# A change to a kernel

A Trainium2 kernel in raw Bass for eight cores. Each change is traced through the code before it is run; then its result is given, and at the end why.

## The inputs

From the reference program:

~~~python
kernel_name = 'mk_hybrid_d2_jaxref_r8_0025a0'
~~~

The reference program's inputs, by name, type and shape, before any split over the cores:

~~~text
L0_attn_a_x: float32 [4, 512, 128]
L0_attn_a_Wq: float32 [128, 128]
L0_attn_a_bq: float32 [128]
L0_attn_a_Wk: float32 [128, 128]
L0_attn_a_bk: float32 [128]
L0_attn_a_Wv: float32 [128, 128]
L0_attn_a_bv: float32 [128]
L0_attn_a_Wo: float32 [128, 128]
L0_attn_a_bo: float32 [128]
L0_attn_b_w_cq: float32 [128, 96]
L0_attn_b_g_qnorm: float32 [96]
L0_attn_b_w_dq_nope: float32 [96, 512]
L0_attn_b_w_dq_rope: float32 [96, 1024]
L0_attn_b_w_ckv: float32 [128, 32]
L0_attn_b_g_kvnorm: float32 [32]
L0_attn_b_w_dk_nope: float32 [32, 512]
L0_attn_b_w_dv: float32 [32, 512]
L0_attn_b_w_krope: float32 [128, 64]
L0_attn_b_w_imp: float32 [128, 1]
L0_attn_b_w_selk: float32 [128, 1536]
L0_attn_b_w_selv: float32 [128, 512]
L0_attn_b_w_wink: float32 [128, 1536]
L0_attn_b_w_winv: float32 [128, 512]
L0_attn_b_w_gate: float32 [128, 3]
L0_attn_b_w_proj: float32 [512, 128]
L0_ffn_n1_w: float32 [128]
L0_ffn_n2_w: float32 [128]
L0_ffn_wq: float32 [128, 128]
L0_ffn_wk: float32 [128, 128]
L0_ffn_wv: float32 [128, 128]
L0_ffn_wo: float32 [128, 128]
L0_ffn_qn_w: float32 [8]
L0_ffn_kn_w: float32 [8]
L0_ffn_gate_w: float32 [4, 128]
L0_ffn_e0_up: float32 [256, 128]
L0_ffn_e0_down: float32 [128, 256]
L0_ffn_e1_w1: float32 [256, 128]
L0_ffn_e1_w2: float32 [256, 128]
L0_ffn_e1_down: float32 [128, 256]
L0_ffn_e2_l1: float32 [256, 128]
L0_ffn_e2_l2: float32 [256, 256]
L0_ffn_e2_l3: float32 [256, 256]
L0_ffn_e2_l4: float32 [128, 256]
L0_ffn_e3_down: float32 [128, 128]
L0_ffn_e3_up: float32 [256, 128]
L0_ffn_e3_out: float32 [128, 256]
L1_attn_a_Wq: float32 [128, 128]
L1_attn_a_bq: float32 [128]
L1_attn_a_Wk: float32 [128, 128]
L1_attn_a_bk: float32 [128]
L1_attn_a_Wv: float32 [128, 128]
L1_attn_a_bv: float32 [128]
L1_attn_a_Wbeta: float32 [128, 128]
L1_attn_a_bbeta: float32 [128]
L1_attn_a_Walpha: float32 [128, 128]
L1_attn_a_balpha: float32 [128]
L1_attn_b_w_qkv: float32 [128, 3072]
L1_attn_b_w_gates: float32 [128, 16]
L1_attn_b_w_out: float32 [1024, 128]
L1_ffn_weight: float32 [128, 128]
L1_ffn_bias: float32 [128]
~~~

## The kernel

This version passes the check below. Parts that the changes do not touch are left out, as marked.

~~~python
from contextlib import ExitStack
import numpy as np
from concourse import mybir
F32 = mybir.dt.float32
BF16 = mybir.dt.bfloat16
ALU = mybir.AluOpType
ACT = mybir.ActivationFunctionType
AX = mybir.AxisListType
P = 128
BATCH, SEQ, D = 4, 512, 128
CORES = 8
NT = SEQ // P
NG = 4
# ... lines 14 to 82 left out
def linear_attention(nc, m, x, weights, tables):
# ... lines 84 to 87 left out
    with ExitStack() as ctx:
        s, used = sems(nc, ctx, "lin", LN_SEMS + "consts swapped x_in tables_in rest_in wqkv_in rows_in ones q_clear k_clear v_clear "
                       "proj low exps high phi vcopy turned laid "
                       "scores masked state_sum state numden numden_out den_turned den_eps rden rden_wide spread normed "
                       "out_sum residual")
        with nc.Block() as block:
# ... lines 94 to 109 left out
            def _(pe):
# ... lines 111 to 126 left out
                def turn(g):
                    for k, pad in enumerate((m.Kp, m.Qp)):
# ... lines 129 to 135 left out
                        mm.then_inc(s["turned"], 1)
# ... lines 137 to 181 left out
                        turn(g + 2)
                    if g + 2 == NG:
                        pe.wait_ge(s["laid"], 2 * NG)
                        for t in range(NT):
                            pe.matmul(m.ps[7][:, t * P:(t + 1) * P], m.ones[0:1, 0:P],
                                      m.w["a_brow"][:, 384:512], start=(t == 0), stop=False,
                                      skip_group_check=True)
                    values(g)
                pe.wait_ge(m.other_weights, 16)
                project(pe, m, s, m.ps[7], m.w["a_wo"], started=True)
            @block.scalar
            def _(act):
                act.wait_ge(s["ones"], 1)
                warm(act, m, ACT.Sqrt)
                ln_scalar(act, m, s)
                warm(act, m, ACT.Exp)
                ln_copy(act, m, s, 0)
                act.wait_ge(s["v_clear"], 4)
                for t in range(NT):
                    act.wait_ge(s["low"], t + 1)
                    act.activation(m.B1[:, t, :], m.B1[:, t, :], ACT.Exp).then_inc(s["exps"], 1)
                    act.wait_ge(s["high"], t + 1)
                    act.copy(m.Vp[:, t, :, 0:8], heads8(m.ps[1 + t][:, 256:384])).then_inc(s["vcopy"], 1)
                def lay(g):
                    act.wait_ge(s["turned"], 2 * g + 1)
                    act.copy(keys_of(g), m.ps[6][:]).then_inc(s["laid"], 1)
                    act.wait_ge(s["turned"], 2 * g + 2)
                    act.copy(m.QTall[:, g, :], m.ps[7][:]).then_inc(s["laid"], 1)
                lay(0)
                lay(1)
                for g in range(NG):
                    if g + 2 < NG:
                        lay(g + 2)
                    take_numden(act, m, s, g, turned_first=g == NG - 1)
            @block.vector
            def _(dve):
                dve.memset(m.ones[:], 1.0).then_inc(s["ones"], 1)
                dve.memset(m.Qp[:], 0.0).then_inc(s["q_clear"], 1)
                dve.wait_ge(s["x_in"], 16)
                ln_vector(dve, m, s)
                dve.wait_ge(s["q_clear"], 1)
                dve.wait_ge(s["k_clear"], 1)
                dve.wait_ge(s["tables_in"], 16)
                def phi(t):
                    dve.wait_ge(s["exps"], t + 1)
                    dve.wait_ge(s["high"], t + 1)
                    for k, pad in enumerate((m.Qp, m.Kp)):
                        r = slice(P * k, P * k + P)
                        dve.tensor_tensor(pad[:, t, :, 0:8], heads8(m.B1[:, t, r]),
                                          heads8(m.B2[:, t, r]), ALU.add).then_inc(s["phi"], 1)
                for t in range(NT):
                    dve.wait_ge(s["proj"], t + 1)
                    dve.tensor_scalar(m.B1[:, t, :], m.ps[1 + t][:, 0:256], 0.0, None,
                                      ALU.min).then_inc(s["low"], 1)
                    dve.tensor_scalar(m.B2[:, t, :], m.ps[1 + t][:, 0:256], 0.0, None,
                                      ALU.max).then_inc(s["high"], 1)
                    if t:
                        phi(t - 1)
                phi(NT - 1)
                def masks(g):
                    if g >= 2:
                        dve.wait_ge(s["numden"], g - 1)
                    dve.wait_ge(s["state_sum"], g + 1)
                    dve.tensor_tensor(m.S[:, g % 2, :, :],
                                      m.ps[4][:, 0:3 * P].rearrange("p (c n) -> p c n", c=3),
                                      m.t["block"].unsqueeze(1).to_broadcast([P, 3, P]), ALU.mult
                                      ).then_inc(s["state"], 1)
                    dve.wait_ge(s["scores"], g + 1)
                    for j in range(4):
                        dve.tensor_tensor(weights_of(g, j).rearrange("p (c i) -> p c i", c=NT),
                                          m.ps[j][:].rearrange("p (c i) -> p c i", c=NT),
                                          m.t["upto"].unsqueeze(1).to_broadcast([P, NT, P]),
                                          ALU.mult).then_inc(s["masked"], 1)
                masks(0)
                masks(1)
                for g in range(NG):
                    invert(dve, m, s, g, 1e-6, from_bank=g == NG - 1)
                    if g + 2 < NG:
                        masks(g + 2)
                    if g + 1 == NG:
                        widen(dve, m, s, g)
                    turn_back(dve, m, s, g)
                dve.wait_ge(s["numden_out"], NG)
                scale_nums(dve, m, s, NG - 1)
                dve.wait_ge(s["out_sum"], 1)
                dve.tensor_tensor(flat(m.X), flat(m.X), m.ps[7][:], ALU.add).then_inc(s["residual"], 1)
            @block.gpsimd
            def _(pool):
                pool.memset(m.Kp[:], 0.0).then_inc(s["k_clear"], 1)
                pool.memset(m.Vp[:, :, :, 0:8], 0.0).then_inc(s["v_clear"], 1)
                pool.memset(m.Vp[:, :, :, 8:9], 1.0).then_inc(s["v_clear"], 1)
                pool.memset(m.Vp[:, :, :, 9:32], 0.0).then_inc(s["v_clear"], 1)
                pool.memset(m.NM[:], 0.0).then_inc(s["v_clear"], 1)
                pool.wait_ge(s["tables_in"], 16)
                pool.tensor_copy(m.identb[:], m.t["ident"]).then_inc(s["consts"], 1)
                pool.tensor_copy(m.mask_qk[:], m.t["mask_qk"]).then_inc(s["consts"], 1)
                pool.tensor_copy(m.mask_kq[:], m.t["mask_kq"])
                for g in range(NG - 1):
                    widen(pool, m, s, g)
                    scale_nums(pool, m, s, g)
        retire(m, ctx, used)
def flat(x):
    return x[:].rearrange("p t d -> p (t d)")
def heads8(x):
    return x.rearrange("p (h d) -> p h d", d=8)
def tile4(padded, t, g):
    return padded[:, t, 4 * g:4 * g + 4, :].rearrange("p h d -> p (h d)")
def take_numden(act, m, s, g, turned_first=False):
    if turned_first:
# ... lines 291 to 303 stand in the diff
        dens = small
    dve.reciprocal(small, dens).then_inc(s["rden"], 1)
def widen(engine, m, s, g):
    engine.wait_ge(s["rden"], g + 1)
    engine.tensor_copy(m.A[:].rearrange("p (n r) -> p n r", r=32), m.g16b[:].unsqueeze(2).to_broadcast([P, 16, 32])
# ... lines 309 to 318 stand in the diff
    act.activation(m.scratch[:, place:place + 1], m.ones[:, 0:1], func)
def keep_warm(pe, m, bank, times):
    for _ in range(times):
        pe.matmul(bank[:, 0:P], m.ident, m.X[:, 0, :], start=True, stop=True)
def project(pe, m, s, bank, weights, started=False):
    for g in range(NG):
        pe.wait_ge(s["normed"], g + 1)
        for t in range(NT):
            mm = pe.matmul(bank[:, t * P:(t + 1) * P], m.Aall[:, g, t * P:(t + 1) * P],
                           weights[:, g * P:(g + 1) * P], start=(g == 0 and t == 0 and not started),
                           stop=(g == NG - 1), skip_group_check=True)
    mm.then_inc(s["out_sum"], 1)
WIDTH = [SEQ - t * P for t in range(NT)]
UNITS = [[(0, 0)], [(1, 0), (3, 384)], [(2, 0)]]
UNIT_AT = [0, 512, 1024]
KEYS_AT = [0, 512, 1024, 512 + 384]
HEAD_COLS = 1280
def unit_cols(u):
    return sum(WIDTH[kt] for kt, _ in UNITS[u])
RMS_SEMS = "sq_sum sq_mean sq_std sq_rstd h_ready h_turned h_laid "
FFN_EPS = 1.1920929e-07
def rms_scalar_sum(act, m, s, after=None):
    for t in range(NT):
        if after:
            act.wait_ge(s[after], t + 1)
        act.activation(m.B1[:, t, 0:P], m.Y[:, t, :], ACT.Square, accum_out=m.sq[:, t:t + 1]
                       ).then_inc(s["sq_sum"], 1)
def rms_scalar_root(act, m, s):
    act.wait_ge(s["sq_mean"], 1)
    act.activation(m.std[:], m.var[:], ACT.Sqrt).then_inc(s["sq_std"], 1)
def rms_vector(dve, m, s):
    dve.wait_ge(s["sq_sum"], NT)
    dve.tensor_scalar(m.var[:], m.sq[:], 1.0 / D, FFN_EPS, ALU.mult, ALU.add).then_inc(s["sq_mean"], 1)
    dve.wait_ge(s["sq_std"], 1)
    dve.reciprocal(m.rstd[:], m.std[:]).then_inc(s["sq_rstd"], 1)
    dve.wait_ge(s["sq_rstd"], 1)
    for t in range(NT):
        dve.tensor_scalar(m.H[:, t, :], m.Y[:, t, :], m.rstd[:, t:t + 1], None, ALU.mult
                          ).then_inc(s["h_ready"], 1)
def rms_tensor(pe, m, s, bank):
    for t in range(NT):
        pe.wait_ge(s["h_ready"], t + 1)
        pe.transpose(m.ps[bank][:, t * P:(t + 1) * P], m.H[:, t, :], m.ident).then_inc(s["h_turned"], 1)
def rms_lay(act, m, s, bank, weight):
    act.wait_ge(s["h_turned"], NT)
    act.activation(m.YT[:], m.ps[bank][:], ACT.Copy, scale=weight).then_inc(s["h_laid"], 1)
PART_COLS, MAX_COL = 64, 32
FIRST_PAIRS = 4
HEAD_PAIRS = 8
MAX_UNITS = [[(0, 0), (2, 128)], [(3, 0)], [(1, 0)]]
def q_slots(q):
    return (q[:, :, 0:24].rearrange("p n (r d) -> p n r d", d=8),
            q[:, :, 40:56].rearrange("p n (r d) -> p n r d", d=8), q[:, :, 24:32])
def k_slots(k):
    return (k[:, :, 8:56].rearrange("p n (r s) -> p n r s", s=16)[:, :, :, 0:8],
            k[:, :, 0:64].rearrange("p n (r s) -> p n r s", s=32)[:, :, :, 16:24], k[:, :, 0:8])
def pair_items():
    early = [("max", pair, u) for pair in (0, 1) for u in range(3)]
    for pair in range(HEAD_PAIRS):
        for u in range(3):
            early.append(("score", pair, u))
            if pair + 2 < HEAD_PAIRS:
                early.append(("max", pair + 2, u))
    return early
PAIR_ITEMS = pair_items()
PAIR_ITEM_AT = {item: n for n, item in enumerate(PAIR_ITEMS)}
def pair_turns():
    order = [("k", 0), ("q", 0), ("k", 1), ("q", 1), ("k", 2), ("max", 0), ("q", 2)]
    for pair in range(HEAD_PAIRS - 1):
        order += [("k", pair + 3)] if pair + 3 < HEAD_PAIRS else []
        order += [("max", pair + 1)]
        order += [("q", pair + 3)] if pair + 3 < HEAD_PAIRS else []
    return order
TURNS = pair_turns()
TURN_AT = {turn: i for i, turn in enumerate(TURNS)}
TURN_BANK = [4 + i % 2 if i < 13 else 4 for i in range(len(TURNS))]
TURN_BEFORE = [max([k for k in range(i) if TURN_BANK[k] == TURN_BANK[i]], default=None) for i in range(len(TURNS))]
LAID = ["laid_by_vector" if what == "q" and pair > 2 else "laid" for what, pair in TURNS]
LAID_COUNT = [LAID[:i + 1].count(LAID[i]) for i in range(len(TURNS))]
def wait_laid(pe, s, i):
# ... lines 399 to 402 left out
def ffn_attention(nc, m):
    q_parts, k_parts = (x[:].rearrange("p t h d -> p (t h d)").bitcast(BF16).rearrange("p (n c) -> p n c", c=PART_COLS)
                        for x in (m.Qp, m.Kp))
    wide = m.Q[:].rearrange("p n c -> p (n c)").bitcast(BF16).rearrange("p (n c) -> p n c", c=SEQ)
    queries, keys = m.QB, wide
    flat_b = [b[:].rearrange("p t c -> p (t c)") for b in (m.B1, m.B2)]
# ... lines 409 to 416 left out
    with ExitStack() as ctx:
        s, used = sems(nc, ctx, "fat", "ln_stats ln_aggr ln_var ln_norms ln_std ln_rstd h_ready h_turned h_laid y_ready "
                       "proj squared vcopy head_sum head_mean head_std head_rstd qk_weight normed_qk weighted cleared "
                       "hi_q hi_k rest_q rest_k mid_q mid_k split turned laid laid_by_vector max_scores maxed "
                       "scores probs cut numden numden_out den_turned rden rden_wide spread normed out_sum residual")
        with nc.Block() as block:
# ... lines 423 to 449 left out
            def _(pe):
# ... lines 451 to 456 left out
                def turn(what, pair):
# ... lines 458 to 468 left out
                    mm.then_inc(s["turned"], 1)
# ... lines 470 to 495 left out
                def second(pair, u):
# ... lines 497 to 500 left out
                    for n, (kt, at) in enumerate(UNITS[u]):
                        for h in range(2):
                            r = slice(64 * h, 64 * h + 64)
                            mm = pe.matmul(banks[:, h, at:at + WIDTH[kt]], keys[r, pair, kt * P:(kt + 1) * P],
                                           queries[r, pair, kt * P:SEQ], start=(n == 0), stop=True, skip_group_check=True)
                    mm.then_inc(s["scores"], 1)
                def values(g, tiles):
                    if g:
                        pe.wait_ge(s["numden_out"], g)
                    for kt in tiles:
                        pe.wait_ge(s["cut"], 4 * (2 * g + 1) + (1, 2, 4, 3)[kt])
                        for n in range(4 * g, 4 * g + 4):
                            mm = pe.matmul(m.ps[5][32 * (n % 4):32 * (n % 4) + 32, kt * P:SEQ], m.Vp[:, kt, n, :],
# ... lines 514 to 555 left out
            def _(act):
# ... lines 557 to 571 left out
                def lay(what, pair):
                    i = TURN_AT[what, pair]
                    act.wait_ge(s["turned"], i + 1)
# ... lines 575 to 617 left out
            def _(dve):
# ... lines 619 to 643 left out
                                      ).then_inc(s["head_mean"], 1)
                def norm_heads(half):
                    r = slice(64 * half, 64 * half + 64)
                    dve.wait_ge(s["head_std"], half + 1)
                    dve.reciprocal(flat(m.hsum)[:, r], m.hstd[:, r]).then_inc(s["head_rstd"], 1)
                    dve.wait_ge(s["head_rstd"], half + 1)
                    for t in (2 * half, 2 * half + 1):
                        dve.wait_ge(s["vcopy"], t + 1)
                        dve.tensor_tensor(qk[:, :, t, :, :],
                                          m.ps[1 + t][:, 0:256].rearrange("p (n j d) -> p n j d", j=2, d=8),
                                          m.hsum[:, t, :].rearrange("p (n j) -> p n j", j=2).unsqueeze(3)
                                          .to_broadcast([P, 16, 2, 8]), ALU.mult).then_inc(s["normed_qk"], 1)
                head_sums(0)
                norm_heads(0)
                head_sums(1)
                norm_heads(1)
                dve.wait_ge(s["normed_qk"], NT)
                dve.wait_ge(s["qk_weight"], 1)
                dve.wait_ge(s["cleared"], 3)
                def split(n, part):
                    hi_q, _, _ = q_slots(q_parts[:, part, :])
                    rows = part.stop - part.start
                    q = qk_flat[:, 0, part, :]
                    dve.tensor_tensor(q, q, m.g16[:, 0:8].unsqueeze(1).to_broadcast([P, rows, 8]), ALU.mult
                                      ).then_inc(s["weighted"], 1)
                    dve.wait_ge(s["weighted"], n + 1)
                    dve.tensor_copy(hi_q, q.unsqueeze(2).to_broadcast([P, rows, 3, 8])).then_inc(s["hi_q"], 1)
                    dve.wait_ge(s["hi_q"], n + 1)
                    dve.tensor_tensor(rest[:, 0, part, :], q, q_parts[:, part, 8:16], ALU.subtract
                                      ).then_inc(s["rest_q"], 1)
                def split_keys(n, part):
                    dve.wait_ge(s["hi_k"], n + 1)
                    dve.tensor_tensor(rest[:, 1, part, :], qk_flat[:, 1, part, :], k_parts[:, part, 8:16],
                                      ALU.subtract).then_inc(s["rest_k"], 1)
                def split_low(n, part):
                    _, _, lo_q = q_slots(q_parts[:, part, :])
                    _, _, lo_k = k_slots(k_parts[:, part, :])
                    dve.wait_ge(s["mid_q"], n + 1)
                    dve.wait_ge(s["rest_q"], n + 1)
                    dve.tensor_tensor(lo_q, rest[:, 0, part, :], q_parts[:, part, 48:56], ALU.subtract
                                      ).then_inc(s["split"], 1)
                    dve.wait_ge(s["mid_k"], n + 1)
                    dve.wait_ge(s["rest_k"], n + 1)
                    dve.tensor_tensor(lo_k, rest[:, 1, part, :], k_parts[:, part, 48:56], ALU.subtract
                                      ).then_inc(s["split"], 1)
                def largest(pair, u):
                    dve.wait_ge(s["max_scores"], 3 * pair + u + 1)
                    for i, at in MAX_UNITS[u]:
                        dve.tensor_reduce(q_parts[:, 8 * pair + 2 * i:8 * pair + 2 * i + 2, MAX_COL:MAX_COL + 1],
                                          pair_banks(m, ("max", pair, u))[:, :, at:at + (i + 1) * P], AX.X, ALU.max,
                                          negate=True).then_inc(s["maxed"], 1)
                def lay_queries(pair):
                    i = TURN_AT["q", pair]
                    dve.wait_ge(s["turned"], i + 1)
                    dve.tensor_copy(queries[:, pair, :], m.ps[TURN_BANK[i]]).then_inc(s[LAID[i]], 1)
                split(0, sets[0])
                split_keys(0, sets[0])
                split_low(0, sets[0])
                split(1, sets[1])
                for u in range(3):
                    largest(0, u)
                split_keys(1, sets[1])
                for u in range(3):
                    largest(1, u)
                split_low(1, sets[1])
                for pair in range(HEAD_PAIRS):
                    ahead, new = pair + 2 < HEAD_PAIRS, pair + 3 < HEAD_PAIRS
                    if ahead:
                        largest(pair + 2, 0)
                        largest(pair + 2, 1)
                    if new:
                        lay_queries(pair + 3)
                    if ahead:
                        largest(pair + 2, 2)
                    if pair in (3, 5, 7):
                        invert(dve, m, s, (pair - 3) // 2)
                    if pair in (4, 6):
                        turn_back(dve, m, s, (pair - 4) // 2)
                turn_back(dve, m, s, NG - 2)
                invert(dve, m, s, NG - 1, from_bank=True)
                widen(dve, m, s, NG - 1)
                turn_back(dve, m, s, NG - 1)
                dve.wait_ge(s["numden_out"], NG)
                scale_nums(dve, m, s, NG - 1)
                dve.wait_ge(s["out_sum"], 1)
                dve.wait_ge(s["y_ready"], NT)
                dve.tensor_tensor(m.Y[:, :, 32:P], m.Y[:, :, 32:P],
                                  m.ps[0][:].rearrange("p (t d) -> p t d", t=NT)[:, :, 32:P],
                                  ALU.add).then_inc(s["residual"], 1)
        retire(m, ctx, used)
HIDDEN = [
    ("e1v_0", (), "f_e1_w2", 0, ACT.Copy), ("e1v_1", (), "f_e1_w2", 128, ACT.Copy),
    ("e1g_0", (), "f_e1_w1", 0, ACT.Silu), ("e1g_1", (), "f_e1_w1", 128, ACT.Silu),
    ("e0_0", (), "f_e0_up", 0, ACT.Gelu), ("e0_1", (), "f_e0_up", 128, ACT.Gelu),
    ("e2a_0", (), "f_e2_l1", 0, ACT.Gelu), ("e2a_1", (), "f_e2_l1", 128, ACT.Gelu),
    ("e3a", (), "f_e3_dn", 0, ACT.Gelu),
    ("e2b_0", ("e2a_0", "e2a_1"), "f_e2_l2", 0, ACT.Gelu),
    ("e2b_1", ("e2a_0", "e2a_1"), "f_e2_l2", 128, ACT.Gelu),
    ("e3b_0", ("e3a",), "f_e3_up", 0, ACT.Gelu), ("e3b_1", ("e3a",), "f_e3_up", 128, ACT.Gelu),
    ("e2c_0", ("e2b_0", "e2b_1"), "f_e2_l3", 0, ACT.Gelu),
    ("e2c_1", ("e2b_0", "e2b_1"), "f_e2_l3", 128, ACT.Gelu),
]
TILE = {h[0]: n for n, h in enumerate(HIDDEN)}
EXPERT_OUT = [(8, 1, ("e1g_0", "e1g_1"), "f_e1_dn"), (10, 0, ("e0_0", "e0_1"), "f_e0_dn"),
              (13, 3, ("e3b_0", "e3b_1"), "f_e3_out"), (14, 2, ("e2c_0", "e2c_1"), "f_e2_l4")]
FLOAT_MAX = float(np.finfo(np.float32).max)
def experts(nc, m, quantize_weight):
    with ExitStack() as ctx:
        s, used = sems(nc, ctx, "moe", RMS_SEMS + "gate_sum logits gmax gshift gexp gsum grec probs gt "
                       "eq eqlow rank_terms rank kept topsum topeps toprec weights hidden_sum hidden gated out_sum "
                       "mixed residual chain weight_ready weight_turned weight_laid")
        with nc.Block() as block:
            @block.sync
            def _(sp):
                clear_stale(sp, m)
            @block.tensor
            def _(pe):
                keep_warm(pe, m, m.ps[5], 10)
                rms_tensor(pe, m, s, 0)
                pe.wait_ge(s["h_laid"], 1)
                outs = list(EXPERT_OUT)
                done = 0
                for n, (name, sources, w, at, func) in enumerate(HIDDEN):
                    if n >= 6:
                        pe.wait_ge(s["hidden"], n - 5)
                    for k, src in enumerate(sources or (None,)):
                        if src:
                            pe.wait_ge(s["hidden"], TILE[src] + 1)
                        rhs = m.hid[:, TILE[src], :] if src else m.YT[:]
                        mm = pe.matmul(m.ps[n % 6][:], m.w[w][:, 256 * k + at:256 * k + at + P], rhs,
                                       start=(k == 0), stop=(k == max(len(sources), 1) - 1))
                    mm.then_inc(s["hidden_sum"], 1)
                    if n == 0:
                        for t in range(NT):
                            mm = pe.matmul(m.ps[7][:, 4 * t:4 * t + 4], m.YT[:, t * P:(t + 1) * P],
                                           m.w["f_gate"], start=True, stop=True)
                        mm.then_inc(s["gate_sum"], 1)
                    while outs and outs[0][0] == n:
                        _, e, (a, b), w = outs.pop(0)
                        pe.wait_ge(s["hidden"], max(TILE[a], TILE[b]) + 1)
                        if e == 1:
                            pe.wait_ge(s["gated"], 2)
                        if done == 0:
                            pe.wait_ge(s["logits"], 1)
                        if done >= 2:
                            pe.wait_ge(s["mixed"], 4 * (done - 1))
                        for t in range(NT):
                            r = slice(t * P, (t + 1) * P)
                            pe.matmul(m.ps[6 + done % 2][:, r], m.hid[:, TILE[a], r], m.w[w][:, 0:P],
                                      start=(t == 0), stop=False, skip_group_check=True)
                            mm = pe.matmul(m.ps[6 + done % 2][:, r], m.hid[:, TILE[b], r],
                                           m.w[w][:, P:256], start=False, stop=True,
                                           skip_group_check=True)
                        mm.then_inc(s["out_sum"], 1)
                        done += 1
                if quantize_weight:
                    pe.wait_ge(s["weight_ready"], 1)
                    pe.wait_ge(s["hidden"], len(HIDDEN))
                    pe.transpose(m.ps[0][:, 0:P], m.PT[:, 0, P:2 * P], m.ident).then_inc(s["weight_turned"], 1)
            @block.scalar
            def _(act):
                rms_scalar_sum(act, m, s)
                rms_scalar_root(act, m, s)
                warm(act, m, ACT.Exp)
                rms_lay(act, m, s, 0, m.w["f_n2"])
                for n, (name, sources, w, at, func) in enumerate(HIDDEN):
                    if n == 2:
                        act.wait_ge(s["gshift"], 1)
                        act.activation(m.g16b[:], m.g16[:], ACT.Exp).then_inc(s["gexp"], 1)
# ... lines 813 to 821 left out
            def _(dve):
# ... lines 823 to 834 left out
                dve.tensor_reduce(m.g4[:], te(m.g16b), AX.X, ALU.add).then_inc(s["gsum"], 1)
# ... lines 836 to 838 left out
                dve.tensor_tensor(te(m.g16), te(m.g16b), over(m.g4b[:]), ALU.mult
# ... lines 840 to 854 left out
                dve.tensor_reduce(m.g16b[:], m.g64[:].rearrange("p (n f) -> p n f", f=4), AX.X,
                                  ALU.add).then_inc(s["rank"], 1)
                dve.wait_ge(s["rank"], 1)
                dve.scalar_tensor_tensor(m.top[:], m.g16b[:], 1.5, m.g16[:], ALU.is_lt, ALU.mult
# ... lines 859 to 869 left out
                for n, (_, e, _, _) in enumerate(EXPERT_OUT):
                    if e == 1:
# ... lines 872 to 877 left out
                        if quantize_weight:
                            quantize(dve, s["chain"], s["weight_ready"], m.w["q_w"], m.PT[:, 0, P:2 * P],
                                     [m.PT[:, i, 0:P] for i in range(4)], m.small, P)
# ... lines 881 to 948 left out
def latent_attention(nc, m, mw):
    scale = 96 ** -0.5
    X = m.banks[:, 0:4, :]
    with ExitStack() as ctx:
        s, used = sems(nc, ctx, "mla", LN_SEMS + "weights chain latent copied squares means roots rroots scalar_normed vector_normed "
                       "turned laid krope rope_parts k_ready k_copied gate_sum gates_in gate_mean gmax gexp gates imp kept places onehot "
# ... lines 955 to 957 left out
                       "picked_sum picked_rden picked_scaled ks_parts ks_ready num_out den_out rden rden_wide spread "
                       "part normed joined last out_sum residual")
# ... lines 960 to 963 left out
        def wait_filled(engine, item):
            engine.wait_ge(s["filled"], ITEM_AT[item] + 1)
        def wait_taken(engine, item):
            who, count = TOOK[ITEM_AT[item]]
            engine.wait_ge(s[who], count)
# ... lines 969 to 985 left out
        def wait_all_moved(engine, kind, times):
            for j in range(4):
                engine.wait_ge(moved(kind, j), times)
# ... lines 989 to 992 left out
        with nc.Block() as block:
# ... lines 994 to 1024 left out
            def _(pe):
# ... lines 1026 to 1028 left out
                def put(item):
# ... lines 1030 to 1052 left out
                    elif kind == "before":
                        pe.wait_ge(s["kept"], 1)
                        pe.matmul(bank[:, KEEP:2 * KEEP], m.ident, m.t["iota"], start=True, stop=True, skip_group_check=True)
                        pe.matmul(bank[:, 0:4], m.t["before"], m.small[:, 20:24], start=False, stop=False, skip_group_check=True)
                        for t in range(1, NT):
                            mm = pe.matmul(bank[:, t:4], m.ones[:], m.small[:, 20:24 - t], start=False, stop=True,
# ... lines 1059 to 1111 left out
                def scores(n, u, parts):
# ... lines 1113 to 1121 left out
                    for part in parts:
                        if part == 3:
                            wait_taken(pe, ("turn", n))
                        for at_piece, (kt, at) in enumerate(UNITS[u]):
                            for j in range(4):
                                r = slice(32 * j, 32 * j + 32)
                                keys = k_part(n, part)[r, kt * P:(kt + 1) * P] if part < 3 else m.onesb[r, :]
                                queries = q_part(g, part)[r, kt * P:SEQ] if part < 3 else m.AUG[n % 2][r, kt * P:SEQ]
# ... lines 1130 to 1133 left out
                def values(n, u, tiles, last):
# ... lines 1135 to 1143 left out
                    for kt in tiles:
                        at = dict(UNITS[u])[kt]
                        for bank in (4, 5) if n == LAST else (4,):
                            for j in range(4):
                                mm = pe.matmul(m.ps[bank][32 * j:32 * j + 32, kt * P:SEQ],
# ... lines 1149 to 1153 left out
                def denominators(n):
                    pe.wait_ge(s["summed"], 3 * n + 3)
                    for j in range(4):
                        mm = pe.matmul(m.ps[5][32 * j:32 * j + 32, P:SEQ], m.ones[:, 0:32], m.den_sum[:, j, P:SEQ],
# ... lines 1158 to 1164 left out
                def latents():
# ... lines 1166 to 1184 left out
                    mm.then_inc(s["turned"], 1)
                def gate_means():
                    pe.wait_ge(s["gates_in"], 1)
                    for t in range(NT):
                        mm = pe.matmul(m.ps[3][:, 272:275], m.ones[:], m.small[:, 4 * t:4 * t + 3], start=(t == 0),
# ... lines 1190 to 1227 left out
                for g in range(NG):
                    pe.wait_ge(s["normed"], min(2 * g + 2, n))
                    pe.wait_ge(s["joined"], g + 1)
                    for t in range(NT):
                        pe.matmul(m.ps[0][:, t * P:(t + 1) * P], m.Aall[:, g, t * P:(t + 1) * P],
# ... lines 1233 to 1241 left out
            def _(act):
# ... lines 1243 to 1304 left out
                def take_num(n):
                    act.wait_ge(s["read"], 3 * n + 3)
                    if n >= 2:
                        act.wait_ge(s["normed"], n - 1)
# ... lines 1309 to 1312 left out
                for t in (0, 1):
                    act.activation(m.B2[:, t, 0:96], m.ps[1][:, t * P:t * P + 96], ACT.Square,
                                   accum_out=m.small[:, 24 + t:25 + t]).then_inc(s["squares"], 1)
                    act.activation(m.B2[:, t, 96:P], m.ps[1][:, t * P + 96:(t + 1) * P], ACT.Square,
                                   accum_out=m.small[:, 28 + t:29 + t]).then_inc(s["squares"], 1)
                act.wait_ge(s["means"], 2)
                act.activation(m.small[:, 40:48], m.small[:, 32:40], ACT.Sqrt).then_inc(s["roots"], 1)
                act.wait_ge(s["rroots"], 1)
                for t in (0, 1):
                    for cols, at in ((slice(0, 96), 56), (slice(96, P), 60)):
                        act.activation(m.H[:, t, cols], m.ps[1][:, t * P + cols.start:t * P + cols.stop], ACT.Copy,
                                       scale=m.small[:, at + t:at + t + 1]).then_inc(s["scalar_normed"], 1)
                act.wait_ge(s["turned"], 1)
                act.activation(m.NCT, m.ps[7][:], ACT.Copy, scale=m.w["m_gqkv"]).then_inc(s["laid"], 1)
                warm(act, m, ACT.Exp)
                for item in OPENING:
# ... lines 1329 to 1332 left out
                    if item == ("latent", 0):
                        act.wait_ge(s["gmax"], 1)
                        act.activation(m.small[:, 52:55], m.small[:, 48:51], ACT.Exp, bias=m.small[:, 51:52]
# ... lines 1336 to 1364 left out
            def _(dve):
                def take(item):
# ... lines 1367 to 1396 left out
                    elif kind == "before":
                        dve.tensor_copy(m.own[:, 16:20], bank[:, 0:4]).then_inc(s["places"], 1)
                        dve.wait_ge(s["places"], 1)
                        for t in range(NT):
                            dve.tensor_scalar(m.onehot[:, t, :].rearrange("p (r k) -> p r k", k=KEEP),
                                              bank[:, KEEP:2 * KEEP].unsqueeze(1).to_broadcast([P, 4, KEEP]),
                                              m.own[:, 16 + t:17 + t], m.small[:, 20 + t:21 + t], ALU.is_equal, ALU.mult
# ... lines 1404 to 1426 left out
                def invert(n):
                    dve.wait_ge(s["read"], 3 * n + 3)
                    if n:
                        dve.wait_ge(s["spread"], n)
                    dve.transpose(m.turned, m.ps[5]).then_inc(s["den_out"], 1)
                    dve.wait_ge(s["den_out"], n + 1)
                    dens = m.turned.rearrange("p (n r) -> p n r", r=32)[:, :, 0]
                    dve.reciprocal(m.g16b[:], dens).then_inc(s["rden"], 1)
                def turn_back(n):
                    dve.wait_ge(s["rden"], n + 1)
                    dve.tensor_copy(m.turned.rearrange("p (n r) -> p n r", r=32),
                                    m.g16b[:].unsqueeze(2).to_broadcast([P, 16, 32])).then_inc(s["rden_wide"], 1)
                    dve.wait_ge(s["rden_wide"], n + 1)
                    if n >= 2:
                        dve.wait_ge(s["normed"], n - 1)
                    dve.transpose(m.dens[n % 2], m.turned).then_inc(s["spread"], 1)
# ... lines 1443 to 1455 left out
                def squares():
                    dve.wait_ge(s["latent"], NT)
                    dve.tensor_copy(m.R[:, 0:2 * P], m.ps[3][:, 0:2 * P]).then_inc(s["copied"], 1)
                    dve.wait_ge(s["copied"], 1)
                    for t in (2, 3):
                        for cols, at in ((slice(0, 96), 24), (slice(96, P), 28)):
                            tile = m.R[:, (t - 2) * P + cols.start:(t - 2) * P + cols.stop]
                            dve.scalar_tensor_tensor(m.B2[:, t, cols], tile, 1.0, tile, ALU.mult, ALU.mult,
                                                     accum_out=m.small[:, at + t:at + t + 1]).then_inc(s["squares"], 1)
                def means():
                    dve.wait_ge(s["squares"], 8)
                    dve.tensor_scalar(m.small[:, 32:36], m.small[:, 24:28], 1.0 / 96, MLA_EPS, ALU.mult, ALU.add
                                      ).then_inc(s["means"], 1)
                    dve.tensor_scalar(m.small[:, 36:40], m.small[:, 28:32], 1.0 / 32, MLA_EPS, ALU.mult, ALU.add
# ... lines 1470 to 1474 left out
                def norm_latents():
                    dve.wait_ge(s["roots"], 1)
                    dve.reciprocal(m.small[:, 56:64], m.small[:, 40:48]).then_inc(s["rroots"], 1)
                    dve.wait_ge(s["rroots"], 1)
                    for t in (2, 3):
                        for cols, at in ((slice(0, 96), 56), (slice(96, P), 60)):
                            dve.tensor_scalar(m.H[:, t, cols], m.R[:, (t - 2) * P + cols.start:(t - 2) * P + cols.stop],
                                              m.small[:, at + t:at + t + 1], None, ALU.mult).then_inc(s["vector_normed"], 1)
                def spread_key(half):
                    r = slice(32 * half, 32 * half + 32)
                    dve.wait_ge(s["k_ready"], half + 1)
                    dve.tensor_copy(m.K1B[r, :, :], m.KR[half][r, :].unsqueeze(1).to_broadcast([32, 4, SEQ])
# ... lines 1487 to 1493 left out
                def largest_gate():
                    dve.wait_ge(s["gate_mean"], 1)
                    link(dve.tensor_scalar(m.small[:, 48:51], m.ps[3][:, 272:275], 1.0 / SEQ, None, ALU.mult))
                    dve.tensor_reduce(m.small[:, 51:52], m.small[:, 48:51], AX.X, ALU.max, negate=True
                                      ).then_inc(s["gmax"], 1)
                def scale_gates():
                    dve.wait_ge(s["gexp"], 1)
                    link(dve.tensor_reduce(m.small[:, 55:56], m.small[:, 52:55], AX.X, ALU.add))
                    link(dve.reciprocal(m.small[:, 16:17], m.small[:, 55:56]))
                    dve.tensor_scalar(m.gates[:], m.small[:, 52:55], m.small[:, 16:17], None, ALU.mult
# ... lines 1504 to 1511 left out
                def rank(t):
                    r, mine = slice(t * P, (t + 1) * P), m.own[:, t:t + 1]
                    link(dve.tensor_scalar(m.R[:, t * P:SEQ], m.imp[:, t * P:SEQ], mine, 0.0, ALU.is_gt, ALU.add,
                                           accum_out=m.own[:, 4 + t:5 + t]))
                    if t:
                        link(dve.tensor_scalar(m.R[:, 0:t * P], m.imp[:, 0:t * P], mine, 0.0, ALU.is_ge, ALU.add,
                                               accum_out=m.own[:, 8 + t:9 + t]))
                    link(dve.scalar_tensor_tensor(m.R[:, r], m.imp[:, r], mine, m.t["below"], ALU.is_equal, ALU.mult,
                                                  accum_out=m.own[:, 12 + t:13 + t]))
                def keep():
                    link(dve.tensor_tensor(m.own[:, 4:8], m.own[:, 4:8], m.own[:, 12:16], ALU.add))
                    link(dve.tensor_tensor(m.own[:, 5:8], m.own[:, 5:8], m.own[:, 9:12], ALU.add))
                    dve.tensor_scalar(m.small[:, 20:24], m.own[:, 4:8], KEEP - 0.5, None, ALU.is_lt).then_inc(s["kept"], 1)
# ... lines 1525 to 1533 left out
                dve.tensor_copy(m.small[:, 0:16].rearrange("p (t e) -> p t e", e=4)[:, :, 0:3],
# ... lines 1535 to 1582 left out
                dve.wait_ge(s["spread"], n + 1)
                dve.tensor_tensor(m.nums[n % 2], m.nums[n % 2], m.dens[n % 2], ALU.mult).then_inc(s["last"], 1)
# ... lines 1585 to 1587 left out
            def _(pool):
# ... lines 1589 to 1601 left out
                def add(n, u):
                    pool.wait_ge(s["cut"], cuts_count(n, u))
                    for kt, at in UNITS[u]:
                        if kt == 0:
                            continue
                        to = m.den_sum[:, :, kt * P:SEQ]
                        before = m.probs[0][:, :, P:SEQ] if kt == 1 else to
# ... lines 1609 to 1614 left out
                def norm(n):
                    g, x = QUADS[n]
                    num, den = m.nums[n % 2], m.dens[n % 2]
                    pool.wait_ge(s["spread"], n + 1)
                    pool.wait_ge(s["num_out"], n + 1)
                    if x == LATENT:
                        pool.tensor_tensor(m.Aall[:, g, :], num, den, ALU.mult).then_inc(s["normed"], 1)
                    else:
                        pool.tensor_tensor(num, num, den, ALU.mult).then_inc(s["part"], 1)
                        pool.wait_ge(s["part"], g + 1)
                        pool.tensor_tensor(m.Aall[:, g, :], m.Aall[:, g, :], num, ALU.add).then_inc(s["normed"], 1)
                def join(g):
                    pool.wait_ge(s["normed"], 2 * g + 1 if g else 2)
                    wait_taken(pool, ("picked", g))
                    pool.tensor_tensor(m.Aall[:, g, :], m.Aall[:, g, :], m.picked_probs, ALU.add).then_inc(s["joined"], 1)
# ... lines 1630 to 1654 left out
def gated_attention(nc, m):
# ... lines 1656 to 1658 left out
    b.logits, b.abs = m.B1, m.B2
    b.kbias = m.A[:, 0:P]
# ... lines 1661 to 1665 left out
    with ExitStack() as ctx:
# ... lines 1667 to 1669 left out
        with nc.Block() as block:
# ... lines 1671 to 1725 left out
            def _(act):
# ... lines 1727 to 1733 left out
                for k, to in enumerate((b.qT, b.kT)):
                    act.wait_ge(s["heads"], k + 1)
                    act.activation(to, m.ps[1 + k][:], ACT.Identity, scale=scale,
                                   bias=m.small[:, k:k + 1]).then_inc(s["heads_laid"], 1)
# ... lines 1738 to 1741 left out
                act.activation(m.small[:, 32:48], m.small[:, 16:32], ACT.Exp).then_inc(s["curves"], 1)
                for h in range(2):
                    act.wait_ge(s["decay_sum"], h + 1)
                    for c in range(NT):
                        n = 2 * c + h
                        act.activation(b.decay[:, h, c * P:(c + 1) * P],
                                       m.ps[3 + h][:, c * P:(c + 1) * P], ACT.Exp,
                                       bias=m.small[:, 48 + n:49 + n]).then_inc(s["decay"], 1)
            @block.vector
            def _(dve):
# ... lines 1752 to 1756 left out
                dve.tensor_scalar(m.small[:, 0:2], m.w["g_bcol"], scale, None, ALU.mult
# ... lines 1758 to 1790 left out
                link(dve.tensor_copy(m.small[:, 16:32], m.ps[7][:, 0:16]))
                dve.tensor_scalar(m.small[:, 48:56], m.small[:, 16:24], -1.0, None, ALU.mult
                                  ).then_inc(s["cum_laid"], 1)
                link(dve.tensor_reduce(sums(m.own[:, 8:16]), per_head(b.beta), AX.X, ALU.add))
                link(dve.tensor_scalar(m.small[:, 8:16], m.own[:, 8:16], 1.0 / 64, None, ALU.mult))
                dve.wait_ge(s["copied"], 2 * NT)
                dve.tensor_tensor(per_head(b.vmean), per_head(b.v),
                                  sums(m.small[:, 8:16]).unsqueeze(3).to_broadcast([P, NT, 2, 64]),
# ... lines 1799 to 1802 left out
                for c in range(NT - 1):
                    for h in range(2):
# ... lines 1805 to 1809 left out
                        else:
                            dve.wait_ge(s["state"], n - 1)
                            dve.scalar_tensor_tensor(b.state[q, c + 1, :], b.state[q, c, :],
                                                     m.small[q, 40 + n:41 + n], new, ALU.mult, ALU.add
# ... lines 1814 to 1820 left out
                for c in range(1, NT):
                    for h in range(2):
                        n, q = 2 * c + h, slice(64 * h, 64 * h + 64)
                        dve.scalar_tensor_tensor(m.X[:, c, q],
                                                 m.ps[7 * h][:, c * P + 64 * h:c * P + 64 * h + 64],
                                                 m.small[:, 32 + n:33 + n], m.X[:, c, q], ALU.mult,
# ... lines 1827 to 1863 left out
def quantized_linear(nc, m, sw=None, out_row=None):
    x, tiles = (m.X, NT) if out_row is None else (m.XS, QT)
    cols, half = tiles * P, tiles * P // HALVES
    with ExitStack() as ctx:
        s, used = sems(nc, ctx, "fp6", LN_SEMS + "weights chain ready turned laid out_sum residual")
        with nc.Block() as block:
# ... lines 1870 to 1880 left out
            def _(dve):
                ln_vector(dve, m, s, x, tiles)
                dve.wait_ge(s["ln_y"], tiles)
                quantize(dve, s["chain"], s["ready"], flat(m.Y)[:, 0:cols], m.H.rearrange("p t d -> p (t d)")[:, 0:cols],
                         [m.PT[:, n, :] for n in range(4)], m.small, cols, HALVES)
# ... lines 1886 to 1891 left out
            def _(pe):
# ... lines 1893 to 1896 left out
                for h in range(HALVES):
# ... lines 1898 to 1900 left out
                    mm.then_inc(s["turned"], 1)
# ... lines 1902 to 1908 left out
            def _(act):
                ln_scalar(act, m, s, tiles)
                for h in range(HALVES):
                    act.wait_ge(s["turned"], h + 1)
# ... lines 1913 to 1929 left out
def capped_attention(nc, m):
    b = Named()
    b.w = m.hid[:, 0:6, :].rearrange("p n c -> p (n c)").rearrange("p (g c) -> p g c", g=PAIRS)
    b.q = [m.B1[:, n, :] for n in range(2)]
# ... lines 1934 to 1937 left out
    b.gate, b.den = m.A[:, 0:256], m.A[:, 256:512]
    b.rden = [m.R[:, 0:256], m.R[:, 256:512]]
# ... lines 1940 to 1949 left out
    with ExitStack() as ctx:
        s, used = sems(nc, ctx, "cap", LN_SEMS + "picks own_x own_y own_turned own_yt gate_sum gates qk qk_laid v v_laid "
                       "scores tanhs probs masked nums dens num_out den rden spread normed "
                       "out_sum residual")
        with nc.Block() as block:
# ... lines 1955 to 1963 left out
            def _(pe):
# ... lines 1965 to 2012 left out
                def denominators(i):
# ... lines 2014 to 2024 left out
                    mm.then_inc(s["dens"], 1)
                def spread(g):
# ... lines 2027 to 2036 left out
                    mm.then_inc(s["spread"], 1)
                def output(g):
                    pe.wait_ge(s["normed"], g + 1)
# ... lines 2040 to 2056 left out
                for g in range(PAIRS):
# ... lines 2058 to 2066 left out
                    if g == PAIRS - 2:
                        for early in range(4):
                            spread(early)
                for g in range(4):
                    output(g)
                for g in range(4, PAIRS):
                    spread(g)
# ... lines 2074 to 2077 left out
            def _(act):
# ... lines 2079 to 2087 left out
                for g in range(PAIRS):
                    if g >= 3:
                        act.wait_ge(s["nums"], g - 2)
                        act.wait_ge(s["dens"], (g - 3) // 2 + 1)
# ... lines 2092 to 2106 left out
            def _(dve):
# ... lines 2108 to 2136 left out
                def invert_half(half):
                    dve.wait_ge(s["dens"], 2 * half + 2)
# ... lines 2139 to 2144 left out
                def normalise(g):
                    dve.wait_ge(s["spread"], g % 2 + 3 if g < 4 else g + 1)
                    dve.wait_ge(s["num_out"], g + 1)
                    dve.tensor_tensor(b.num[:, g, :], b.num[:, g, :], spread_of(g), ALU.mult).then_inc(s["normed"], 1)
# ... lines 2149 to 2178 left out
def more_memory(sb, m, b12):
# ... lines 2180 to 2182 left out
    m.QB = sb("QB", [P, 8, SEQ], BF16)
    wide = sb("probs", [P, 3, 3, SEQ])
# ... lines 2185 to 2187 left out
    m.Aall = sb("Aall", [P, NG, SEQ])
    m.g16, m.g16b, m.top = (sb(n, [P, 16]) for n in ("g16", "g16b", "top"))
    m.g64, m.g64b = (sb(n, [P, 64]) for n in ("g64", "g64b"))
    m.g4, m.g4b = (sb(n, [P, 4]) for n in ("g4", "g4b"))
    big = sb("big", [P, 15 * SEQ])
    m.big = big
    m.WQT = sb("WQT", [P, P])
    m.hid = big[:].rearrange("p (n c) -> p n c", c=SEQ)
    m.mw = big[:, 0:2 * M_COLS].rearrange("p (n c) -> p n c", c=M_COLS)
    m.K1, m.K1B = sb("K1", [P, 4, SEQ]), sb("K1B", [P, 4, SEQ], BF16)
    m.KW = [m.K1[:], m.Qp[:].rearrange("p t h d -> p (t h d)").rearrange("p (j n) -> p j n", n=SEQ)]
    spread = m.Kp[:].rearrange("p t h d -> p (t h d)").bitcast(BF16).rearrange("p (j n) -> p j n", n=SEQ)
    m.KWB = sb("KWB", [P, 4, SEQ], BF16)
    m.stage, m.latent_stage = [spread[:, 0:3, :], spread[:, 3:6, :]], spread[:, 6, :]
# ... lines 2202 to 2209 left out
    m.turned = big[:, spare + 512 * 6:spare + 512 * 7]
# ... lines 2211 to 2214 left out
    m.nums, m.dens = ([own[:], big[:, spare + 512 * n:spare + 512 * n + 512]] for n, own in ((4, m.A), (5, m.R)))
    m.NM, m.onesb = sb("NM", [P, NT, P], BF16), sb("onesb", [P, P], BF16)
    m.AUG = [sb(f"AUG{n}", [P, SEQ], BF16) for n in range(2)]
    m.scratch = sb("scratch", [P, 8])
    m.small, m.own, m.gates = sb("small", [P, 64]), sb("own", [P, 20]), sb("gates", [P, 3])
# ... lines 2220 to 2222 left out
    m.den_sum = sb("den_sum", [P, 4, SEQ])
    m.KS_blocks = cols[:, 4096 + P:4096 + 4 * P].rearrange("p (n c) -> p n c", c=P)
    m.H2, m.onehot = m.A[:, 0:P], m.Aall[:, 1, :].rearrange("p (t c) -> p t c", t=NT)
def program(nc, x, weights, tables, m_weights, s_weights, out):
    with ExitStack() as ctx:
# ... lines 2228 to 2234 left out
        m.ps = [m.banks[:, i, :] for i in range(8)]
# ... lines 2236 to 2244 left out
        m.YT = sb("YT", [P, SEQ])
# ... lines 2246 to 2248 left out
        m.Q = sb("Q", [P, 2 * NG, SEQ])
        m.QTall = m.Q[:, 0:NG, :]
        b12 = sb("B12", [P, 2 * NT * 256])
        m.B1, m.B2 = (b12[:, 1024 * n:1024 * n + 1024].rearrange("p (t c) -> p t c", t=NT) for n in range(2))
        m.PT = sb("PT", [P, 4, SEQ])
        m.R, m.A = sb("R", [P, SEQ]), sb("A", [P, SEQ])
# ... lines 2255 to 2275 left out
def tables(place):
    i = np.arange(P)
    k, q = i[:, None], i[None, :]
    angle = np.outer(np.arange(SEQ, dtype=np.float32),
# ... lines 2280 to 2296 left out
def kernel(**inputs):
# ... lines 2298 to 2314 left out
    return out.reshape(BATCH, SEQ, D)
# ... lines 2316 to 2358 left out
~~~

## The check

Each version is built for the chip and then run in the instruction-level simulator with its race detector on. The run must end, and the outputs must be finite and agree with the reference within bounds. A version can fail by a data race, a semaphore race, a deadlock, NaN or inf, wrong values, a read of memory that it has not written, or a refusal by the build. The simulator fills memory that was never written with NaN and refuses most reads of bytes that still belong to an earlier tile. The race detector takes semaphore waits and drains, with what follows from them, as order. Queue order serves between TensorE's matmuls and transposes, except in the row-tile case below; on another engine it does not order a compute instruction's write after an earlier compute instruction's read, whatever the distance. It also counts as data races, when nothing orders them, two engines on one PSUM bank and 32-partition quadrant, reads included; two matmuls from different row tiles of one tiling mode into one bank and quadrant; and two Pool instructions in which different Q7 cores both read or both write the same 16 partitions, the cores being counted from each operand's start partition. A wait on an engine's compute instruction covers its earlier compute instructions. Most reads of SBUF or PSUM bytes last written under another tensor's name are refused, padding included.

## Change 1, to the kernel above

~~~diff
--- before.py
+++ after.py
@@ -291,13 +291,16 @@
         act.wait_ge(s["den_turned"], g + 1)
     act.wait_ge(s["numden"], g + 1)
     act.copy(m.Aall[:, g, :], m.ps[5][:]).then_inc(s["numden_out"], 1)
+def last_turned(m):
+    return m.B1[:].rearrange("p t c -> p (t c)")[:, 0:SEQ]
 def invert(dve, m, s, g, eps=0.0, from_bank=False):
     dve.wait_ge(s["numden" if from_bank else "numden_out"], g + 1)
-    if g:
+    if g and not from_bank:
         dve.wait_ge(s["normed"], g)
-    dve.transpose(m.R[:], m.ps[5][:] if from_bank else m.Aall[:, g, :]).then_inc(s["den_turned"], 1)
+    turned = last_turned(m) if from_bank else m.R[:]
+    dve.transpose(turned, m.ps[5][:] if from_bank else m.Aall[:, g, :]).then_inc(s["den_turned"], 1)
     dve.wait_ge(s["den_turned"], g + 1)
-    dens, small = m.R[:].rearrange("p (n r) -> p n r", r=32)[:, :, 8], m.g16b[:]
+    dens, small = turned.rearrange("p (n r) -> p n r", r=32)[:, :, 8], m.g16b[:]
     if eps:
         dve.tensor_scalar(small, dens, eps, None, ALU.add).then_inc(s["den_eps"], 1)
         dve.wait_ge(s["den_eps"], g + 1)
@@ -309,10 +312,11 @@
                        ).then_inc(s["rden_wide"], 1)
 def turn_back(dve, m, s, g):
     dve.wait_ge(s["rden_wide"], g + 1)
-    dve.transpose(m.R[:], m.A[:]).then_inc(s["spread"], 1)
+    dve.transpose(last_turned(m) if g == NG - 1 else m.R[:], m.A[:]).then_inc(s["spread"], 1)
 def scale_nums(engine, m, s, g):
     engine.wait_ge(s["spread"], g + 1)
-    engine.tensor_tensor(m.Aall[:, g, :], m.Aall[:, g, :], m.R[:], ALU.mult).then_inc(s["normed"], 1)
+    engine.tensor_tensor(m.Aall[:, g, :], m.Aall[:, g, :], last_turned(m) if g == NG - 1 else m.R[:], ALU.mult
+                         ).then_inc(s["normed"], 1)
 def warm(act, m, func, again=0):
     place = [ACT.Sqrt, ACT.Exp, ACT.Gelu, ACT.Silu].index(func)
     place += 4 * again
~~~

### Trace

1. The hunks in order.
   - A new helper `last_turned(m)` gives the first 512 columns of flattened `m.B1`, `[P, 512]` fp32.
   - `invert`: the wait `normed >= g` is kept only when `from_bank` is false. The transpose target and the source of `dens` become `last_turned(m)` for `from_bank`, else `m.R`.
   - `turn_back`: for g == 3 the transpose of `m.A` goes to `last_turned(m)`.
   - `scale_nums`: for g == 3 the multiplier is `last_turned(m)`.
   - Users: the linear phase and `ffn_attention`, both with `from_bank` only at g = 3. `latent_attention` has its own `invert(n)` and `turn_back(n)`.

2. The helper's shape. `m.B1` is `b12[:, 0:1024]` viewed as t=4, c=256, so `p t c -> p (t c)` is contiguous and 0:SEQ covers tiles t = 0 and 1. It is fp32 in SBUF, starting at partition 0, like `m.R`. Every access under this name belongs to the one tensor `B12`. The new multiply has two SBUF inputs starting at partition 0, so the different-quadrant condition in the Trainium skill's VectorE page is not met. Each read of the helper follows a full 512-column transpose into it. Nothing here is illegal.

3. Can the early write to B1 hit older readers? In the linear phase ScalarE rewrites B1 in place with `.then_inc(s["exps"], 1)`. DVE's `phi(t)` reads it after `dve.wait_ge(s["exps"], t + 1)`. By `invert(3)` DVE has waited on its own `den_turned` for g = 0, 1, 2, and such a wait covers its earlier instructions, so `phi`'s reads are ordered. Where `weights_of` places its tiles is left out. If it used B1, PE would read it for the values, and `dve.wait_ge(s["numden"...], 4)` comes before the transpose, covering PE work up to the last values. In the ffn phase `flat_b` uses are partly left out; the same `numden >= 4` wait stands first. No printed access conflicts.

4. Does the removed wait leave `m.A` or `m.g16b` exposed? `g16b` is read by Pool's `widen(2)`, which increments `rden_wide` to 3. DVE runs `turn_back(2)` before `invert(3)` in both phases, and it holds `dve.wait_ge(s["rden_wide"], 3)`. So the reciprocal of g = 3 comes after that read. `m.A` is read by the transpose of `turn_back(2)` and rewritten by DVE's `widen(3)`. On DVE queue order does not order a write after a read, but `widen(3)` first waits `rden >= 4`, an increment by a later DVE instruction, which covers that transpose. Both close by a wait on the page.

5. The second B1 use: `turn_back(3)` overwrites the buffer that the strided `dens` view of `invert(3)` read. The reader is `dve.reciprocal(small, dens)`, incrementing `rden` to 4. `widen(3)` waits `rden >= 4` before `turn_back(3)`, so the read is over. `scale_nums(3)` reads B1 after `spread >= 4`. Ordered.

6. `m.R`: Pool's `scale_nums(2)` may still be reading R while DVE proceeds. With g = 3 redirected, DVE no longer writes R in the rest of either block. The data hazard that the removed wait covered is gone.

7. What else hung on that wait? The semaphore `normed` has two incrementing engines. Pool: `for g in range(NG - 1): widen(pool...); scale_nums(pool...)` gives three increments. DVE: `scale_nums(dve, m, s, NG - 1)` gives the fourth. In the linear phase `project` waits step by step: `pe.wait_ge(s["normed"], g + 1)`, g = 0..3, and then reads `m.Aall[:, g, ...]`.
   - g = 0: DVE waits nothing on `normed`.
   - g = 1: `invert(1)` waits `normed >= 1`.
   - g = 2: `invert(2)` waits `normed >= 2`.
   - g = 3: formerly `normed >= 3`; now no wait.
   So DVE knows of two Pool increments when it enters the last group. Is the third ordered before DVE's own increment by another path?

8. The waits of DVE after `turn_back(2)` raises `spread` to 3:
   - `numden >= 4`: PE;
   - `den_turned >= 4`, `rden >= 4`: DVE itself;
   - `rden_wide >= 4`: the fourth increment is DVE's `widen(3)`, and the third is Pool's `widen(2)`, which precedes Pool's `scale_nums(2)`;
   - `spread >= 4`: DVE itself;
   - `numden_out >= 4`: ScalarE, whose printed `take_numden` waits are `den_turned` and `numden`.
   None follows Pool's `scale_nums(2)`. PE's `numden` would have to wait on `normed`; the linear phase's `values` lines are left out, and the printed start of ffn's `values` waits on `numden_out` and `cut`. No printed line supplies the order, and `project` is placed after the values. The wait on `out_sum` comes only after DVE's increment.

9. Running the counts: Pool has done g = 0 and 1, so `normed` = 2. DVE sets `spread` = 3, and Pool begins the g = 2 multiply over 512 columns. DVE goes on through transpose, reciprocal, widen, transpose and multiply. If DVE's increment lands first, `normed` = 3 comes from Pool's two plus DVE's one. Then `pe.wait_ge(s["normed"], 3)` passes while Pool is still writing `m.Aall[:, 2, :]`, and PE reads numerators not yet divided. Even if Pool normally finishes first, the wait for 3 can be met by either engine's increment, with no order between them. The ffn phase has the same two incrementers; its PE lines at the end are left out.

10. Weighing. The B1 redirection is sound, R is no longer written in the last group, and A and g16b are closed by waits. What remains is `normed`: dropping `normed >= 3` on DVE takes away the only printed order between Pool's third and DVE's fourth increment, while PE waits for the intermediate value 3. A read race on `Aall[:, 2, :]` is the consequence, but the ambiguous wait comes before it, and a detector based on ordering needs no unlucky timing. The forecast is a semaphore race on `normed`, first in the linear phase's `project`.

Verdict before the run: it fails with a semaphore race (chance of passing: 8 in 100).

### Result

The version failed with a semaphore race.

~~~text
SemaphoreRace: DVE (I-520) increments semaphore 140:lin_normed from 3 to 4 and is not ordered after PE (I-335)'s wait for it >= 3, which can be met by Pool (I-545) (incremented it to 3) and also by this update: on hardware the wait may pass after either.
~~~

## Trying a fix

Steps 7 to 9 found this fault. DVE I-520 is the multiply of `scale_nums(3)`, raising `lin_normed` from 3 to 4; Pool I-545 is that of `scale_nums(2)`; PE I-335 is the wait for 3 in `project`. The shared `scale_nums` can supply the missing order for both phases.

~~~diff
--- before.py
+++ after.py
@@ -316,4 +316,6 @@
 def scale_nums(engine, m, s, g):
     engine.wait_ge(s["spread"], g + 1)
+    if g == NG - 1:
+        engine.wait_ge(s["normed"], g)
     engine.tensor_tensor(m.Aall[:, g, :], m.Aall[:, g, :], last_turned(m) if g == NG - 1 else m.R[:], ALU.mult
                          ).then_inc(s["normed"], 1)
~~~

DVE now waits for `normed >= 3` just before its own multiply, so its increment to 4 follows the three Pool increments that PE's wait counts. The early transposes into B1 stay ahead of that wait. Pool's third increment needs only `rden`, `spread` and `numden_out` counts already due by then, so no cycle arises. The remaining risk is a left-out user of `B12` in either phase that the semaphore race hid. Chance of passing: 88 in 100.

The patched version passed the check.

The pass confirms that DVE's increment now follows the three Pool increments in the linear phase, a cure; the patched version was not run on a chip. The final DVE multiply can no longer overlap Pool's g = 2 multiply; the B1 redirection stays. Pool's `ffn_attention` lines are left out, so "for both phases" rests on a guess there, and that coverage was not tested alone. "needs only `rden`, `spread` and `numden_out` counts" is false: Pool also waits `tables_in`, and the `numden_out` wait is DVE's, in `invert`.

## Why change 1 failed

For a wait for at least a count, an increment that it did not count is safe when ordered after the wait, or after the increments that the wait counted. The message applies that rule. Before the change, `if g:` gave DVE the second kind of order in `invert(3)`.

A chip could be harmed: the Trainium skill's architecture page says engines synchronize only through semaphores, so PE could read `m.Aall[:, 2, :]` before Pool finishes.

The trace in hindsight. Steps 7 to 9 decided it, and they hold. Step 5 is false for the linear phase: there `eps` is 1e-6, so the strided view is read by `dve.tensor_scalar(small, dens, eps, None, ALU.add)`, and the reciprocal then reads `small`. Its conclusion stands, because DVE waits `den_eps >= 4` and then `rden >= 4` before `turn_back(3)`. Step 8's list omits that `den_eps` wait, which is on DVE itself and gives no order with Pool. Step 9's remark that the ffn phase has the same two incrementers rests on Pool lines that are left out; only DVE's `scale_nums(dve, m, s, NG - 1)` is printed there.

Step 3 leans on left-out lines for `weights_of` and `flat_b`, and step 8 on the left-out linear `values`. The failure settles step 8: no hidden PE path orders DVE's increment. The pass with the B1 redirection unchanged settles step 3's doubt for the check. Step 10's read race on `Aall[:, 2, :]` has the same cause; the patched version does not have it, since PE's wait for 3 can now be met only once Pool's third increment has landed.

To carry over. When a wait is removed, for example because a renamed buffer no longer needs it, check whether that wait also ordered the increments of a semaphore that more than one engine raises and that some engine waits on at intermediate values.
